# A change to a kernel

A Trainium2 kernel in raw Bass for eight cores. Each change is traced through the code before it is run; then its result is given, and at the end why.

## The inputs

The reference program's inputs, by name, type and shape, before any split over the cores:

~~~text
x: float32 [16, 128, 256]
ctx_2048: float32 [16, 128, 256]
mask_BxS2_bk0: bool [16, 128]
L0_attn_ln_g: float32 [256]
L0_attn_ln_b: float32 [256]
L0_attn_Wq: float32 [256, 256]
L0_attn_bq: float32 [256]
L0_attn_Wk: float32 [256, 256]
L0_attn_bk: float32 [256]
L0_attn_Wv: float32 [256, 256]
L0_attn_bv: float32 [256]
L0_attn_Wo: float32 [256, 256]
L0_attn_bo: float32 [256]
L0_xattn_norm_w: float32 [256]
L0_xattn_wq: float32 [256, 256]
L0_xattn_wk: float32 [256, 256]
L0_xattn_wv: float32 [256, 256]
L0_xattn_wo: float32 [256, 256]
L0_xattn_wg: float32 [256, 256]
L0_ffn_gate_w: float32 [8, 256]
L0_ffn_wd: float32 [8, 64, 256]
L0_ffn_bd: float32 [8, 64]
L0_ffn_wu: float32 [8, 256, 64]
L0_ffn_bu: float32 [8, 256]
L0_ffn_ws_d: float32 [64, 256]
L0_ffn_bs_d: float32 [64]
L0_ffn_ws_u: float32 [256, 64]
L0_ffn_bs_u: float32 [256]
~~~

## The kernel

This version passes the check below. Parts that the changes do not touch are left out, as marked.

~~~python
import concourse.bass as bass
from concourse import mybir
from contextlib import ExitStack
F32 = mybir.dt.float32
BF16 = mybir.dt.bfloat16
U8 = mybir.dt.uint8
ALU = mybir.AluOpType
ACT = mybir.ActivationFunctionType
AX = mybir.AxisListType
CORES = 8
BATCH = 16
NB = BATCH // CORES
P = 128
D = 256
KC = D // P
NH = 16
DH = D // NH
NR = 4
NJ = 2
HJ = NH // NJ
NE = 8
BD = 64
EC = NE * BD // P
HALF = KC * P
SCALE = DH ** -0.5
BIG = -1.0e30
EPS_LN = 1e-5
EPS_RMS = 1e-6
def decoder_layer(nc, x, ctx_in, mask_rows_in, mask_cols_in, cols_in, rows_in, wa_in, wo_a_in, wb_in, wdn_in,
                  wup_in, wsu_in, bsd_in, out):
    es = ExitStack()
    with es:
        def sb(name, shape, dt=F32):
            return es.enter_context(nc.sbuf_tensor(name, shape, dt))
        def sem(name):
            return es.enter_context(nc.semaphore(name))
        def each(name, shape, dt=F32):
            return [sb(f"{name}{b}", shape, dt) for b in range(NB)]
        def sems(names):
            return [[sem(f"{n}{b}") for b in range(NB)] for n in names.split()]
        identf = sb("identf", [P, P])
        identb = sb("identb", [P, P], BF16)
        ones = sb("ones", [P, P])
        warm_bf = sb("warm_bf", [P, P], BF16)
        neg_half = sb("neg_half", [P, 2])
        causal = sb("causal", [P, P], BF16)
        head_row = sb("head_row", [P, HJ, P], BF16)
        parity = sb("parity", [P, 2])
        other = sb("other", [P, 2])
        other_big = sb("other_big", [P, 2])
        expert_row = sb("expert_row", [P, EC, P], BF16)
        wa = sb("wa", [P, 3, KC, D])
        wo_a = sb("wo_a", [P, KC, D])
        wb = sb("wb", [P, 5, KC, D])
        wdn = sb("wdn", [P, KC, NE * BD + BD + NE])
        wup = sb("wup", [P, EC, D])
# ... lines 57 to 71 left out
        key_bias = sb("key_bias", [P, NB])
        mask_t = each("mask_t", [P, 2, P])
        x_in, xn, x_bo = (each(n, [P, D]) for n in ("x_in", "xn", "x_bo"))
        c_t = sb("c_t", [P, NB, KC, P])
        t1, t2, t3 = (each(n, [P, KC, P]) for n in ("t1_", "t2_", "t3_"))
        q_a, q_b = (each(n, [P, KC, 2, P]) for n in ("q_a", "q_b"))
        k_a, k_b = (each(n, [P, KC, P]) for n in ("k_a", "k_b"))
        q_m, k_m = (each(n, [P, 2, KC, P], BF16) for n in ("q_m", "k_m"))
        v_a, v_b = (each(n, [P, NH // 2, 3, DH]) for n in ("v_a", "v_b"))
        den_a = sb("den_a", [P, 3, DH])
        den_b = each("den_b", [P, 3, DH])
        nm = each("nm", [P, NJ, HJ], BF16)
        nmt = each("nmt", [P, NJ, P], BF16)
        e = each("e", [P, NR, KC, 2, P])
        rec = each("rec", [P, HALF])
        o_t = each("o_t", [P, KC, P])
        y_a, y_b, z_b, gate, x1, xr, x2, x2_b, o_out = (each(n, [P, D]) for n in (
            "y_a", "y_b", "z_b", "gate", "x1_", "xr", "x2_", "x2_b", "o_out"))
        st_x, st_a, st_b, st_c = (each(n, [P, 6]) for n in ("st_x", "st_a", "st_b", "st_c"))
        mv_x, mv_a, mv_b, mv_c = (each(n, [P, 2]) for n in ("mv_x", "mv_a", "mv_b", "mv_c"))
        ve_x, ve_b, ve_c, rs_x, rs_b, rs_c = (each(n, [P, 1]) for n in ("ve_x", "ve_b", "ve_c", "rs_x", "rs_b", "rs_c"))
        ve_a, rs_a = (each(n, [P, 2]) for n in ("ve_a", "rs_a"))
        warm = sb("warm", [P, 1])
        lg, top8, is_above, is_second, count, taken, chosen, side, comb = (
            each(n, [P, NE]) for n in "lg top8 is_above is_second count taken chosen side comb".split())
        gap, above = (each(n, [P, 1]) for n in ("gap", "above"))
        rth = each("rth", [P, 3])
        comb4 = each("comb4", [P, 1 + 3, NE], BF16)
        comb4_t = each("comb4_t", [P, P], BF16)
        h, hc = (each(n, [P, EC, P]) for n in ("h", "hc"))
        hs = each("hs", [P, P])
        S = es.enter_context(nc.psum_tensor("S", [P, NR, KC, 2, P], F32))
        GA, GB = ([es.enter_context(nc.psum_tensor(f"{n}{b}", [P, 512], F32)) for b in range(NB)] for n in ("GA", "GB"))
        (vec_ld, mask_ld, c_ld, wqk_ld, wv_ld, woa_ld, rows_ld, wkv_ld, wqg_ld, wob_ld, wdn_ld, wup_ld,
         wsu_ld, bsd_ld) = (sem(n) for n in "vec_ld mask_ld c_ld wqk_ld wv_ld woa_ld rows_ld wkv_ld wqg_ld "
                            "wob_ld wdn_ld wup_ld wsu_ld bsd_ld".split())
        x_ld, = sems("x_ld")
        out_st = sem("out_st")
        (warm_ok, fill_ok, ident_ok, pattern_ok, bias_ok, keys_ok) = (
            sem(n) for n in "warm_ok fill_ok ident_ok pattern_ok bias_ok keys_ok".split())
        (max_mm, nm_ok, mt_mm, mt_sb, s_mm, e_ok, sum_mm, att_mm, o_ok, wo_mm) = sems(
            "max_mm nm_ok mt_mm mt_sb s_mm e_ok sum_mm att_mm o_ok wo_mm")
        (vex_ok, rsx_ok, xn_ok, xbo_ok, t1_mm, t1_sb, qka_mm, qka0_sb, qka1_sb, va_mm, va_sb, em_ok, vea_ok, rsa_ok,
         xr_ok) = sems("vex_ok rsx_ok xn_ok xbo_ok t1_mm t1_sb qka_mm qka0_sb qka1_sb va_mm va_sb em_ok vea_ok rsa_ok "
                       "xr_ok")
        (kb_mm, kb_sb, vb_mm, vb_sb, den_ok, km_ok, t2_mm, t2_sb, qb_mm, qm_ok, qb0_sb, qb1_sb, gate_mm, gate_ok, veb_ok, rsb_ok,
         x2_ok, x2b_ok) = sems("kb_mm kb_sb vb_mm vb_sb den_ok km_ok t2_mm t2_sb qb_mm qm_ok qb0_sb qb1_sb gate_mm gate_ok "
                               "veb_ok rsb_ok x2_ok x2b_ok")
        (t3_mm, t3_sb, lg_mm, lg_sb, h_mm, h_ok, hs_mm, hs_ok, gap_ok, rth_ok, comb_ok, ct_mm, ct_sb, ce_mm, hc_ok,
         up_mm, vec_ok, rsc_ok, out_ok) = sems(
             "t3_mm t3_sb lg_mm lg_sb h_mm h_ok hs_mm hs_ok gap_ok rth_ok comb_ok ct_mm ct_sb ce_mm hc_ok "
             "up_mm vec_ok rsc_ok out_ok")
        def job(n, j):
            return n * NJ + j + 1
        def chunks(t):
            return t.rearrange("p (c t) -> p c t", c=KC)
        def bank(r):
            return S[:, r, :, :, :].rearrange("p c a k -> p (c a k)")
        def up_bank(b):
            return (GA[0], bank(3))[b][:, 0:D]
        def spread_bank(b):
            return (GB[0], bank(1))[b]
        def flat(t):
            return t.rearrange("p c t -> p (c t)")
        def pairs(t):
            return t.rearrange("p (h a d) -> p h a d", a=2, d=DH)
        block = es.enter_context(nc.Block())
        @block.sync
        def _(sp):
            def load(dst, src, loaded):
                sp.dma_start(dst, src).then_inc(loaded, 16)
            load(x_in[0][:, :], x[0], x_ld[0])
# ... lines 144 to 147 left out
            load(wb[:, 2:4], wb_in[:, 2:4], wkv_ld)
            load(mask_u8[:, :, :].rearrange("p b k -> p (b k)"), mask_rows_in.to_broadcast([P, NB * P]), mask_ld)
            load(maskc_u8[:, :], mask_cols_in, mask_ld)
            load(wo_a[:, :, :], wo_a_in, woa_ld)
            load(row_bc[:, :, :].rearrange("p a n -> p (a n)"), rows_in.to_broadcast([P, 3 * D]), rows_ld)
            load(wb[:, 0:2], wb_in[:, 0:2], wqg_ld)
            load(wb[:, 4], wb_in[:, 4], wob_ld)
# ... lines 155 to 163 left out
        def _(pool):
            gp = nc.gpsimd
            def rstd(b, ve, rs, ve_ok, rs_ok):
                pool.wait_ge(ve_ok[b], 1)
                gp.tensor_tensor(rs[b][:, :], ve[b][:, :], neg_half[:, 0:rs[b].shape[1]], ALU.pow).then_inc(rs_ok[b], 1)
            def residual_a(b):
                if b == 0:
                    pool.wait_ge(rows_ld, 16)
                pool.wait_ge(xn_ok[b], 1)
                gp.tensor_tensor(x_bo[b][:, :], x_in[b][:, :], row_bc[:, 0, :], ALU.add).then_inc(xbo_ok[b], 1)
            def residual_c(b):
                pool.wait_ge(x2_ok[b], 1)
                gp.tensor_tensor(x2_b[b][:, :], x2[b][:, :], row_bc[:, 1, :], ALU.add).then_inc(x2b_ok[b], 1)
            def counted_keys(b):
                if b == 0:
                    pool.wait_ge(keys_ok, 1)
                gp.tensor_tensor(den_b[b][:, 0::2, :], den_a[:, 0::2, :],
                                 counted[:, b:b + 1].unsqueeze(1).to_broadcast([P, 2, DH]), ALU.mult).then_inc(den_ok[b], 1)
            def drop_later_keys(b, j):
                pool.wait_ge(e_ok[b], job(0, j))
                weights = e[b][:, 2 * j:2 * j + 2, :, :, :].rearrange("p r c a q -> p (r c a) q")
                gp.affine_select(out=weights, in_=weights, compare_op=ALU.is_ge, fill=0.0, base=0, pattern=[[0, HJ], [1, P]],
                                 channel_multiplier=-1).then_inc(em_ok[b], 1)
            gp.memset(identf[:, :], 0.0)
            gp.memset(identb[:, :], 0.0).then_inc(ident_ok, 1)
            pool.wait_ge(ident_ok, 1)
            for ident in (identf, identb):
                last = gp.affine_select(out=ident[:, :], in_=ident[:, :], compare_op=ALU.not_equal, fill=1.0,
                                        base=0, pattern=[[-1, P]], channel_multiplier=1)
            last.then_inc(ident_ok, 1)
            gp.memset(causal[:, :], 0.0)
            gp.memset(head_row[:, :, :], 1.0).then_inc(pattern_ok, 1)
            pool.wait_ge(fill_ok, 1)
            rstd(0, ve_x, rs_x, vex_ok, rsx_ok)
            pool.wait_ge(pattern_ok, 1)
            gp.affine_select(out=causal[:, :], in_=causal[:, :], compare_op=ALU.is_ge, fill=BIG,
                             base=0, pattern=[[-1, P]], channel_multiplier=1)
            gp.affine_select(out=head_row[:, :, :], in_=head_row[:, :, :], compare_op=ALU.is_equal, fill=0.0,
                             base=0, pattern=[[1, HJ], [0, P]], channel_multiplier=-1).then_inc(pattern_ok, 1)
            rstd(1, ve_x, rs_x, vex_ok, rsx_ok)
            for b in range(NB):
                gp.memset(v_a[b][:, :, 1, :], 0.0)
                gp.memset(v_b[b][:, :, 1, :], 0.0)
                gp.memset(den_b[b][:, 1, :], 0.0).then_inc(den_ok[b], 1)
            gp.memset(expert_row[:, :, :], 0.0).then_inc(pattern_ok, 1)
            for part in range(1 + 3):
                pool.wait_ge(pattern_ok, 3 + part)
                view = expert_row[:, :, :].rearrange("e j (a b) -> e j a b", a=2)
                gp.affine_select(out=view, in_=view, compare_op=ALU.not_equal, fill=0.5, base=NE * part,
                                 pattern=[[2, EC], [1, 2], [0, BD]], channel_multiplier=-1).then_inc(pattern_ok, 1)
            drop_later_keys(0, 0)
            drop_later_keys(0, 1)
            counted_keys(0)
            counted_keys(1)
            residual_a(0)
            residual_a(1)
# ... lines 220 to 226 left out
            residual_c(1)
            rstd(0, ve_c, rs_c, vec_ok, rsc_ok)
            rstd(1, ve_c, rs_c, vec_ok, rsc_ok)
        @block.scalar
        def _(act):
            ac = nc.scalar
            act.dma_start(vecs[:, :], cols_in).then_inc(vec_ld, 16)
            act.wait_ge(fill_ok, 1)
            ac.activation(warm[:, :], neg_half[:, 0:1], ACT.Exp)
            act.wait_ge(vec_ld, 16)
            def normed_a(b):
                act.wait_ge(t1_mm[b], 1)
                ac.activation(t1[b][:, 0, :], GA[b][:, 0:P], ACT.Identity, scale=g_col[:, 0:1],
                              bias=b_col[:, 0:1]).then_inc(t1_sb[b], 1)
            def queries_keys_a(b):
                if b == 0:
                    act.wait_ge(bias_ok, 1)
                act.wait_ge(qka_mm[b], 1)
                for a in range(2):
                    ac.activation(q_a[b][:, 0, a, :], GB[b][:, 0:P], ACT.Identity, scale=parity[:, a:a + 1],
                                  bias=bq_par[:, 0, a:a + 1])
                ac.activation(k_a[b][:, 0, :], GB[b][:, P:2 * P], ACT.Identity, bias=bk_col[:, 0:1]).then_inc(qka0_sb[b], 1)
            def values_b(b):
                if b == 0:
                    act.wait_ge(keys_ok, 1)
                act.wait_ge(vb_mm[b], 1)
                ac.activation(v_b[b][:, :, 0::2, :], pairs((bank(1), GA[0])[b][:, 0:D]), ACT.Copy,
                              scale=valid[:, b:b + 1]).then_inc(vb_sb[b], 1)
            def keys_b(b):
                act.wait_ge(kb_mm[b], 1)
                ac.activation(flat(k_b[b][:, :, :]), (bank(0), GA[1])[b][:, 0:HALF], ACT.Copy).then_inc(kb_sb[b], 1)
            def turned_maxima(n, b, j):
                act.wait_ge(mt_mm[b], job(n, j))
                ac.activation(nmt[b][0:HJ, j, :], S[0:HJ, 2 * j, 0, 0, 0:P // 2].bitcast(BF16), ACT.Copy).then_inc(mt_sb[b], 1)
            def weights(n, b, j):
                act.wait_ge(s_mm[b], job(n, j))
                ac.activation(e[b][:, 2 * j:2 * j + 2, :, :, :].rearrange("p r c a q -> p (r c a q)"),
                              S[:, 2 * j:2 * j + 2, :, :, :].rearrange("p r c a q -> p (r c a q)"), ACT.Exp,
                              scale=SCALE, bias=(0.0, key_bias[:, b:b + 1])[n]).then_inc(e_ok[b], 1)
            def normed_b(b):
                act.wait_ge(t2_mm[b], 1)
                ac.activation(t2[b][:, 0, :], GA[b][:, 0:P], ACT.Copy, scale=nw_col[:, 0:1]).then_inc(t2_sb[b], 1)
            def queries_b(b):
                act.wait_ge(qb_mm[b], 1)
                for a in range(2):
                    last = ac.activation(q_m[b][:, a, 0, :], GB[b][:, 0:P], ACT.Identity,
                                         scale=parity[:, a:a + 1], bias=other[:, a:a + 1])
                last.then_inc(qm_ok[b], 1)
                for a in range(2):
                    last = ac.activation(q_b[b][:, 0, a, :], GB[b][:, 0:P], ACT.Copy, scale=parity[:, a:a + 1])
                last.then_inc(qb0_sb[b], 1)
            def gate_b(b):
                act.wait_ge(gate_mm[b], 1)
                ac.activation(gate[b][:, :], GA[b][:, 0:D], ACT.Tanh, scale=0.5).then_inc(gate_ok[b], 1)
            def share_of_two(b):
                act.wait_ge(gap_ok[b], 1)
                ac.activation(rth[b][:, 0:1], gap[b][:, :], ACT.Tanh, scale=0.5).then_inc(rth_ok[b], 1)
            def turned_x2():
                act.wait_ge(t3_mm[1], 1)
                ac.activation(t3[1][:, 0, :], GA[1][:, 0:P], ACT.Copy).then_inc(t3_sb[1], 1)
            def shared_inner(b):
                if b == 0:
                    act.wait_ge(bsd_ld, 16)
                act.wait_ge(hs_mm[b], 1)
                ac.activation(hs[b][0:BD, :], GB[b][0:BD, 0:P], ACT.Gelu, bias=bsd_col[:, :]).then_inc(hs_ok[b], 1)
            def inner(b):
                act.wait_ge(h_mm[b], 1)
                for j in range(EC):
                    last = ac.activation(h[b][:, j, :], GA[b][:, j * P:(j + 1) * P], ACT.Gelu, bias=bd_col[:, j:j + 1])
                last.then_inc(h_ok[b], 1)
            normed_a(0)
            queries_keys_a(0)
            normed_a(1)
            queries_keys_a(1)
            turned_maxima(0, 0, 0)
            turned_maxima(0, 0, 1)
            weights(0, 0, 0)
            weights(0, 0, 1)
            turned_maxima(0, 1, 0)
            turned_maxima(0, 1, 1)
            weights(0, 1, 0)
            weights(0, 1, 1)
            normed_b(0)
            keys_b(0)
            queries_b(0)
            values_b(0)
            gate_b(0)
            turned_maxima(1, 0, 0)
            keys_b(1)
            turned_maxima(1, 0, 1)
            values_b(1)
            weights(1, 0, 0)
            normed_b(1)
            weights(1, 0, 1)
            queries_b(1)
            gate_b(1)
            turned_maxima(1, 1, 0)
            turned_maxima(1, 1, 1)
            weights(1, 1, 0)
            weights(1, 1, 1)
            ac.activation(warm[:, :], neg_half[:, 0:1], ACT.Gelu)
            share_of_two(0)
            shared_inner(0)
            inner(0)
# ... lines 331 to 335 left out
        def _(dve):
            v = nc.vector
            def statistics(b, y, st, mv, ve, ve_ok, rms=False):
                v.bn_stats(st[b][:, :], y[b][:, :])
                dve.drain()
                v.bn_aggr(mv[b][:, :], st[b][:, :])
                dve.drain()
                last = v.tensor_scalar(ve[b][:, 0:1], mv[b][:, 1:2], EPS_LN, None, ALU.add)
                if rms:
                    last = v.tensor_scalar(ve[b][:, 1:2], mv[b][:, 1:2], 1.0 + EPS_RMS, EPS_RMS * EPS_LN, ALU.mult, ALU.add)
                last.then_inc(ve_ok[b], 1)
            def normed(b, dst, y, mv, rs, i=0):
                return v.tensor_scalar(dst[b][:, :], y[b][:, :], mv[b][:, 0:1], rs[b][:, i:i + 1], ALU.subtract, ALU.mult)
            def statistics_x(b):
                dve.wait_ge(x_ld[b], 16)
                statistics(b, x_in, st_x, mv_x, ve_x, vex_ok)
            def norm_x(b):
                dve.wait_ge(rsx_ok[b], 1)
                normed(b, xn, x_in, mv_x, rs_x).then_inc(xn_ok[b], 1)
            def normed_a(b):
                dve.wait_ge(t1_mm[b], 1)
                v.tensor_scalar(t1[b][:, 1, :], GB[b][:, 0:P], g_col[:, 1:2], b_col[:, 1:2], ALU.mult,
                                ALU.add).then_inc(t1_sb[b], 1)
            def queries_keys_a(b):
                dve.wait_ge(qka_mm[b], 2)
                for a in range(2):
                    v.tensor_scalar(q_a[b][:, 1, a, :], GA[b][:, 0:P], parity[:, a:a + 1], bq_par[:, 1, a:a + 1], ALU.mult, ALU.add)
                v.tensor_scalar(k_a[b][:, 1, :], GA[b][:, P:2 * P], bk_col[:, 1:2], None, ALU.add).then_inc(qka1_sb[b], 1)
            def normed_b(b):
                dve.wait_ge(t2_mm[b], 1)
                v.tensor_scalar(t2[b][:, 1, :], GB[b][:, 0:P], nw_col[:, 1:2], None, ALU.mult).then_inc(t2_sb[b], 1)
            def queries_b(b):
                dve.wait_ge(qb_mm[b], 2)
                for a in range(2):
                    last = v.tensor_scalar(q_m[b][:, a, 1, :], GA[b][:, 0:P], parity[:, a:a + 1], other[:, a:a + 1],
                                           ALU.mult, ALU.add)
                last.then_inc(qm_ok[b], 1)
                for a in range(2):
                    last = v.tensor_scalar(q_b[b][:, 1, a, :], GA[b][:, 0:P], parity[:, a:a + 1], None, ALU.mult)
                last.then_inc(qb1_sb[b], 1)
            def values_a(b):
                if b == 0:
                    dve.wait_ge(rows_ld, 16)
                dve.wait_ge(va_mm[b], 1)
                v.tensor_tensor(v_a[b][:, :, 0::2, :], pairs(GA[b][:, 0:D]), pairs(row_bc[:, 2, :]), ALU.add).then_inc(va_sb[b], 1)
            def maxima(n, b, j):
                dve.wait_ge(max_mm[b], job(n, j))
                v.tensor_reduce(nm[b][:, j, :], S[:, 2 * j:2 * j + 2, :, :, :].rearrange("p r c a k -> p (r c a) k"),
                                op=ALU.max, axis=AX.X, negate=True).then_inc(nm_ok[b], 1)
            def attended(n, b):
                dve.wait_ge(sum_mm[b], n + 1)
                v.reciprocal(rec[b][:, :], GA[b][:, 0:HALF])
                dve.drain()
                dve.wait_ge(att_mm[b], n + 1)
                v.tensor_tensor(flat(o_t[b][:, :, :]), GB[b][:, 0:HALF], rec[b][:, :], ALU.mult).then_inc(o_ok[b], 1)
            def add_a(b):
                dve.wait_ge(xbo_ok[b], 1)
                dve.wait_ge(wo_mm[b], 1)
                v.tensor_tensor(y_a[b][:, :], GB[b][:, 0:D], x_bo[b][:, :], ALU.add)
                dve.drain()
                statistics(b, y_a, st_a, mv_a, ve_a, vea_ok, rms=True)
            def norm_a(b):
                dve.wait_ge(rsa_ok[b], 1)
                normed(b, xr, y_a, mv_a, rs_a, 1).then_inc(xr_ok[b], 1)
                normed(b, x1, y_a, mv_a, rs_a, 0)
            def masked_keys_b(b):
                dve.wait_ge(kb_sb[b], 1)
                for a in range(2):
                    last = v.scalar_tensor_tensor(out=k_m[b][:, a, :, :], in0=k_b[b][:, :, :], scalar=parity[:, a:a + 1],
                                                  in1=mask_t[b][:, a, :].unsqueeze(1).to_broadcast([P, KC, P]),
                                                  op0=ALU.mult, op1=ALU.add)
                last.then_inc(km_ok[b], 1)
            def add_b(b):
                dve.wait_ge(gate_ok[b], 1)
                dve.wait_ge(wo_mm[b], 2)
                v.scalar_tensor_tensor(out=z_b[b][:, :], in0=gate[b][:, :], scalar=1.0, in1=GB[b][:, 0:D],
                                       op0=ALU.add, op1=ALU.mult)
                dve.drain()
                v.scalar_tensor_tensor(out=y_b[b][:, :], in0=z_b[b][:, :], scalar=0.5, in1=x1[b][:, :],
                                       op0=ALU.mult, op1=ALU.add)
                dve.drain()
                statistics(b, y_b, st_b, mv_b, ve_b, veb_ok)
            def norm_b(b):
                dve.wait_ge(rsb_ok[b], 1)
                normed(b, x2, y_b, mv_b, rs_b).then_inc(x2_ok[b], 1)
            def turned_x2(b):
                dve.wait_ge(t3_mm[b], 1)
                if b == 0:
                    v.tensor_copy(t3[b][:, 0, :], GA[b][:, 0:P]).then_inc(t3_sb[b], 1)
                v.tensor_copy(t3[b][:, 1, :], GB[b][:, 0:P]).then_inc(t3_sb[b], 1)
            def logits(b):
                dve.wait_ge(lg_mm[b], 1)
                v.tensor_copy(lg[b][:, :], bank(1)[:, 0:NE]).then_inc(lg_sb[b], 1)
            def router_gap(b):
                dve.drain()
                v.max(top8[b][:, :], lg[b][:, :])
                largest, second = top8[b][:, 0:1], top8[b][:, 1:2]
                dve.drain()
                v.tensor_tensor(gap[b][:, :], largest, second, ALU.subtract).then_inc(gap_ok[b], 1)
                v.tensor_scalar(is_second[b][:, :], lg[b][:, :], second, None, ALU.is_equal)
                v.tensor_tensor(above[b][:, :], largest, second, ALU.is_gt)
                v.tensor_scalar(is_above[b][:, :], lg[b][:, :], second, None, ALU.is_gt)
# ... lines 438 to 456 left out
            def turned_weights(b):
                dve.wait_ge(ct_mm[b], 1)
                v.tensor_copy(comb4_t[b][0:4 * NE, :], bank(2)[0:4 * NE, 0:P // 2].bitcast(BF16)).then_inc(ct_sb[b], 1)
                v.tensor_scalar(hs[b][BD:BD + NE, :], bank(2)[0:NE, P // 2:P // 2 + P], 0.5, None, ALU.mult).then_inc(ct_sb[b], 1)
            def weighted(b):
                dve.wait_ge(h_ok[b], 1)
                dve.wait_ge(ce_mm[b], 1)
                for half in range(2):
                    v.tensor_tensor(flat(hc[b][:, 2 * half:2 * half + 2, :]), flat(h[b][:, 2 * half:2 * half + 2, :]),
                                    spread_bank(b)[:, 2 * half * P:(2 * half + 2) * P], ALU.mult).then_inc(hc_ok[b], 1)
            def statistics_c(b):
                dve.wait_ge(up_mm[b], 1)
                statistics(b, [up_bank(0), up_bank(1)], st_c, mv_c, ve_c, vec_ok)
            def norm_c(b):
                dve.wait_ge(rsc_ok[b], 1)
                normed(b, o_out, [up_bank(0), up_bank(1)], mv_c, rs_c).then_inc(out_ok[b], 1)
            def masks():
# ... lines 474 to 477 left out
                dve.drain()
                v.tensor_reduce(mask_any[:, :], mask_f[:, :, :], op=ALU.max, axis=AX.X)
                dve.drain()
                v.tensor_scalar(none_valid[:, :], mask_any[:, :], -1.0, 1.0, ALU.mult, ALU.add)
# ... lines 482 to 485 left out
                dve.drain()
                v.tensor_scalar(key_bias[:, :], counted[:, :], -BIG, BIG, ALU.mult, ALU.add).then_inc(keys_ok, 1)
                for b in range(NB):
                    for a in range(2):
                        v.tensor_scalar(mask_t[b][:, a, :], mask_f[:, b, :], other_big[:, a:a + 1], None, ALU.mult)
                dve.drain()
            v.memset(warm_bf[:, :], 1.0).then_inc(warm_ok, 1)
            v.memset(neg_half[:, :], -0.5)
            v.memset(ones[:, :], 1.0)
            v.memset(den_a[:, 0::2, :], 1.0)
            v.memset(den_a[:, 1, :], 0.0)
            for b in range(NB):
                v.memset(nmt[b][:, :, :], 0.0)
                v.memset(comb4_t[b][:, :], 0.0)
                last = v.memset(hs[b][:, :], 0.0)
            last.then_inc(fill_ok, 1)
            dve.wait_ge(ident_ok, 2)
            v.reduce_sum(parity[:, :], identf[:, :].rearrange("p (r a d) -> p a r d", a=2, d=DH), axis=AX.XY)
            statistics_x(0)
            norm_x(0)
            v.tensor_scalar(other[:, :], parity[:, :], -1.0, 1.0, ALU.mult, ALU.add)
            dve.wait_ge(vec_ld, 16)
            for k in range(KC):
                last = v.tensor_scalar(bq_par[:, k, :], parity[:, :], bq_col[:, k:k + 1], None, ALU.mult)
            last.then_inc(bias_ok, 1)
            normed_a(0)
            statistics_x(1)
# ... lines 513 to 562 left out
        def _(pe):
            mm = nc.tensor.matmul
            def project_t(dst, w, src, m):
                for k in range(KC):
                    last = mm(dst, w[:, k, m * P:(m + 1) * P], src[:, k, :], start=(k == 0), stop=(k == KC - 1))
                return last
            def project(dst, src, w):
                for k in range(KC):
                    last = mm(dst, src[:, k, :], w[:, k, :], start=(k == 0), stop=(k == KC - 1))
                return last
            def turn(banks, src):
                for k, dst in enumerate(banks):
                    last = nc.tensor.transpose(dst[:, 0:P], src[:, k * P:(k + 1) * P], identf[:, :])
                return last
            def high(t):
                return t.bitcast(BF16)[:, 1::2]
            def keep_clock(r, n):
                for _ in range(n):
                    mm(bank(r).rearrange("p (n k) -> p n k", k=P), warm_bf[:, :],
                       warm_bf[:, :].unsqueeze(1).to_broadcast([P, 4, P]), start=True, stop=True)
            def turn_x(b):
                pe.wait_ge(xn_ok[b], 1)
                turn((GA[b], GB[b]), xn[b]).then_inc(t1_mm[b], 1)
            def query_key_a(b, c):
                pe.wait_ge(t1_sb[b], 2)
                if b == 0:
                    pe.wait_ge(wqk_ld, 16)
                dst = (GB, GA)[c][b]
                project_t(dst[:, 0:P], wa[:, 0], t1[b], c)
                project_t(dst[:, P:2 * P], wa[:, 1], t1[b], c).then_inc(qka_mm[b], 1)
            def value_a(b):
                pe.wait_ge(qka1_sb[b], 1)
                if b == 0:
                    pe.wait_ge(wv_ld, 16)
                project(GA[b][:, 0:D], t1[b], wa[:, 2]).then_inc(va_mm[b], 1)
            def maxima_a(b, j):
                if j == 0:
                    if b == 0:
                        pe.wait_ge(pattern_ok, 2)
                    pe.wait_ge(qka0_sb[b], 1)
                    pe.wait_ge(qka1_sb[b], 1)
                if b == 1:
                    pe.wait_ge(e_ok[0], job(0, j))
                for r in (2 * j, 2 * j + 1):
                    mm(S[:, r, :, :, :].rearrange("p c a k -> p (c a) k"), identb[:, :],
                       causal[:, :].unsqueeze(1).to_broadcast([P, 4, P]), start=True, stop=False, skip_group_check=True)
                for c in range(KC):
                    for a in range(2):
                        for r in (2 * j, 2 * j + 1):
                            g = slice(32 * r, 32 * r + 32)
                            last = mm(S[:, r, c, a, :], high(q_a[b][g, c, a, :]), high(k_a[b][g, c, :]),
                                      start=False, stop=True, skip_group_check=True)
                last.then_inc(max_mm[b], 1)
            def turn_maxima(n, b, j):
                pe.wait_ge(nm_ok[b], job(n, j))
                nc.tensor.transpose(S[0:HJ, 2 * j, 0, 0, 0:P // 2].bitcast(BF16), nm[b][:, j, :], identb[:, :]).then_inc(mt_mm[b], 1)
            def scores(n, b, j):
                q, k = ((q_a, k_a), (q_b, k_b))[n]
                if n == 1:
                    pe.wait_ge(qb0_sb[b], 1)
                    pe.wait_ge(qb1_sb[b], 1)
                pe.wait_ge(mt_sb[b], job(n, j))
                for i, r in enumerate((2 * j, 2 * j + 1)):
                    for c in range(KC):
                        for a in range(2):
                            mm(S[:, r, c, a, :], head_row[:, 4 * i + 2 * c + a, :], nmt[b][:, j, :],
                               start=(c == 0 and a == 0), stop=False, skip_group_check=True)
                for c in range(KC):
                    for r in (2 * j, 2 * j + 1):
                        g = slice(32 * r, 32 * r + 32)
                        last = mm(S[:, r, c, :, :], k[b][g, c, :], q[b][g, c, :, :], start=False, stop=True,
                                  skip_group_check=True)
                last.then_inc(s_mm[b], 1)
            def attend(n, b):
                v_, den = ((v_a, den_a), (v_b, den_b[b]))[n]
                for a in range(2):
                    for r in range(NR):
                        last = mm(chunks(GA[b][32 * r:32 * r + 32, 0:HALF]), den[:, a:a + 2, :].rearrange("p a d -> p (a d)"),
                                  e[b][:, r, :, a, :], start=(a == 0), stop=(a == 1))
                last.then_inc(sum_mm[b], 1)
                for c in range(KC):
                    for a in range(2):
                        for r in range(NR):
                            last = mm(GB[b][32 * r:32 * r + 32, c * P:(c + 1) * P],
                                      v_[b][:, NR * c + r, a:a + 2, :].rearrange("p a d -> p (a d)"), e[b][:, r, c, a, :],
                                      start=(a == 0), stop=(a == 1))
                last.then_inc(att_mm[b], 1)
            def attend_a(b):
                pe.wait_ge(em_ok[b], NJ)
                pe.wait_ge(den_ok[b], 1)
                pe.wait_ge(va_sb[b], 1)
                attend(0, b)
            def out_a(b):
                pe.wait_ge(o_ok[b], 1)
                project(GB[b][:, 0:D], o_t[b], wo_a).then_inc(wo_mm[b], 1)
            def key_b(b):
                if b == 0:
                    pe.wait_ge(wkv_ld, 16)
                    pe.wait_ge(c_ld, 16)
                    pe.wait_ge(e_ok[1], job(0, 0))
                else:
                    pe.wait_ge(o_ok[1], 1)
                for c in range(KC):
                    last = project_t((bank(0), GA[1])[b][:, c * P:(c + 1) * P], wb[:, 2], c_t[:, b], c)
                last.then_inc(kb_mm[b], 1)
            def value_b(b):
                if b == 1:
                    pe.wait_ge(gate_ok[0], 1)
                project((bank(1), GA[0])[b][:, 0:D], c_t[:, b], wb[:, 3]).then_inc(vb_mm[b], 1)
            def turn_xr(b):
                if b == 1:
                    pe.wait_ge(kb_sb[1], 1)
                pe.wait_ge(xr_ok[b], 1)
                turn((GA[b], GB[b]), xr[b]).then_inc(t2_mm[b], 1)
            def query_b(b):
                if b == 0:
                    pe.wait_ge(wqg_ld, 16)
                pe.wait_ge(t2_sb[b], 2)
                for c, dst in enumerate((GB[b], GA[b])):
                    project_t(dst[:, 0:P], wb[:, 0], t2[b], c).then_inc(qb_mm[b], 1)
            def gate_b(b):
                pe.wait_ge(qb1_sb[b], 1)
                project(GA[b][:, 0:D], t2[b], wb[:, 1]).then_inc(gate_mm[b], 1)
            def maxima_b(b, j):
                if j == 0:
                    pe.wait_ge(qm_ok[b], 2)
                    pe.wait_ge(km_ok[b], 1)
                    if b == 0:
                        pe.wait_ge(kb_sb[0], 1)
                        pe.wait_ge(vb_sb[0], 1)
                pe.wait_ge(e_ok[1 - b], job(b, j))
                for c in range(KC):
                    for a in range(2):
                        for r in (2 * j, 2 * j + 1):
                            g = slice(32 * r, 32 * r + 32)
                            last = mm(S[:, r, c, a, :], q_m[b][g, a, c, :], k_m[b][g, a, c, :], start=True, stop=True,
                                      skip_group_check=True)
                last.then_inc(max_mm[b], 1)
            def attend_b(b):
                pe.wait_ge(e_ok[b], job(1, NJ - 1))
                pe.wait_ge(den_ok[b], 2)
                pe.wait_ge(gate_ok[b], 1)
                if b == 0:
                    pe.wait_ge(vb_sb[1], 1)
                attend(1, b)
            def out_b(b):
                if b == 0:
                    pe.wait_ge(wob_ld, 16)
                pe.wait_ge(o_ok[b], 2)
                project(GB[b][:, 0:D], o_t[b], wb[:, 4]).then_inc(wo_mm[b], 1)
            def turn_x2(b):
                pe.wait_ge(x2_ok[b], 1)
                turn((GA[b], GB[b]), x2[b]).then_inc(t3_mm[b], 1)
            def logits(b):
                if b == 0:
                    pe.wait_ge(wdn_ld, 16)
                else:
                    pe.wait_ge(lg_sb[0], 1)
                pe.wait_ge(t3_sb[b], 2)
                project(bank(1)[:, 0:NE], t3[b], wdn[:, :, NE * BD + BD:]).then_inc(lg_mm[b], 1)
            def down(b, part):
                for j in part:
                    for k in range(KC):
                        last = mm(GA[b][:, j * P:(j + 1) * P], wdn[:, k, j * P:(j + 1) * P], t3[b][:, k, :],
                                  start=(k == 0), stop=(k == KC - 1))
                if j == EC - 1:
                    last.then_inc(h_mm[b], 1)
            def shared_down(b):
                for k in range(KC):
                    last = mm(GB[b][0:BD, 0:P], wdn[:, k, NE * BD:NE * BD + BD], t3[b][:, k, :],
                              start=(k == 0), stop=(k == KC - 1))
                last.then_inc(hs_mm[b], 1)
            def turn_comb(b):
                if b == 0:
                    pe.wait_ge(e_ok[1], job(1, 1))
                else:
                    pe.wait_ge(ct_sb[0], 2)
                pe.wait_ge(comb_ok[b], 1)
                nc.tensor.transpose(bank(2)[0:NE, P // 2:P // 2 + P], comb[b][:, :], identf[:, :])
                nc.tensor.transpose(bank(2)[0:4 * NE, 0:P // 2].bitcast(BF16), comb4[b][:, :, :].rearrange("p a e -> p (a e)"),
                                    identb[:, :]).then_inc(ct_mm[b], 1)
            def spread(b):
                if b == 0:
                    pe.wait_ge(pattern_ok, 7)
                if b == 0:
                    pe.wait_ge(hs_ok[0], 1)
                pe.wait_ge(ct_sb[b], 1)
                for j in range(EC):
                    last = mm(spread_bank(b)[:, j * P:(j + 1) * P], expert_row[:, j, :], comb4_t[b][:, :], start=True, stop=True)
                last.then_inc(ce_mm[b], 1)
            def up_shared(b):
                if b == 0:
                    pe.wait_ge(wsu_ld, 16)
                pe.wait_ge(ct_sb[b], 2)
                pe.wait_ge(hs_ok[b], 1)
                mm(up_bank(b), hs[b][:, :], wsu[:, :], start=False, stop=False)
            def residual_c(b):
                pe.wait_ge(x2b_ok[b], 1)
                if b == 0:
                    pe.wait_ge(h_ok[0], 1)
                mm(up_bank(b), identf[:, :], x2_b[b][:, :], start=True, stop=False)
            def up(b, j):
                if b == 0:
                    pe.wait_ge(wup_ld, 16)
                pe.wait_ge(hc_ok[b], j // 2 + 1)
                last = mm(up_bank(b), hc[b][:, j, :], wup[:, j, :], start=False, stop=(j == EC - 1))
                if j == EC - 1:
                    last.then_inc(up_mm[b], 1)
            pe.wait_ge(warm_ok, 1)
            keep_clock(3, 10)
            pe.wait_ge(ident_ok, 2)
            turn_x(0)
            keep_clock(3, 2)
            query_key_a(0, 0)
            query_key_a(0, 1)
            turn_x(1)
            query_key_a(1, 0)
            maxima_a(0, 0)
            query_key_a(1, 1)
            maxima_a(0, 1)
            value_a(0)
            turn_maxima(0, 0, 0)
            value_a(1)
            scores(0, 0, 0)
            turn_maxima(0, 0, 1)
            keep_clock(3, 2)
            scores(0, 0, 1)
            maxima_a(1, 0)
            maxima_a(1, 1)
            turn_maxima(0, 1, 0)
            attend_a(0)
            scores(0, 1, 0)
            turn_maxima(0, 1, 1)
            out_a(0)
            scores(0, 1, 1)
            key_b(0)
            turn_xr(0)
            value_b(0)
            query_b(0)
            attend_a(1)
            maxima_b(0, 0)
            maxima_b(0, 1)
            gate_b(0)
            out_a(1)
            turn_maxima(1, 0, 0)
            key_b(1)
            scores(1, 0, 0)
            turn_maxima(1, 0, 1)
            value_b(1)
            turn_xr(1)
            scores(1, 0, 1)
            query_b(1)
            attend_b(0)
            maxima_b(1, 0)
            maxima_b(1, 1)
            gate_b(1)
            turn_maxima(1, 1, 0)
            keep_clock(1, 2)
            scores(1, 1, 0)
            out_b(0)
            turn_maxima(1, 1, 1)
            keep_clock(3, 2)
            scores(1, 1, 1)
            pe.wait_ge(e_ok[1], job(1, 0))
            keep_clock(0, 2)
            turn_x2(0)
            keep_clock(0, 2)
            logits(0)
            attend_b(1)
            shared_down(0)
            down(0, (0, 1))
            out_b(1)
            down(0, (2, 3))
            turn_comb(0)
            keep_clock(0, 6)
            spread(0)
            residual_c(0)
# ... lines 840 to 854 left out
def kernel(x, ctx_2048, mask_BxS2_bk0, L0_attn_ln_g, L0_attn_ln_b, L0_attn_Wq, L0_attn_bq, L0_attn_Wk,
# ... lines 856 to 861 left out
    A = np.asarray
    def k_rows(*ws):
        w = np.concatenate(ws, axis=1)
        return w.reshape(-1, P, w.shape[1]).transpose(1, 0, 2)
    def matrices(*ws):
        return np.stack([k_rows(w) for w in ws], axis=1)
    def columns(*vs):
        return np.concatenate([A(v).reshape(-1, P) for v in vs]).T
    wd, wu, mask = A(L0_ffn_wd), A(L0_ffn_wu), A(mask_BxS2_bk0)
    split = [
        ("x", A(x).reshape(CORES, NB, P, D)),
        ("ctx", A(ctx_2048).reshape(CORES, NB, P, KC, P).transpose(0, 4, 1, 3, 2)),
        ("mask_rows", mask.reshape(CORES, 1, NB * P)),
        ("mask_cols", mask.reshape(CORES, NB, P).transpose(0, 2, 1)),
    ]
# ... lines 877 to 889 left out
    for name, a in split + repeated:
        own = [np.ascontiguousarray(part) for part in a] if name in dict(split) else [np.ascontiguousarray(a)] * CORES
        for in_map, part in zip(in_maps, own):
            in_map[f"in_{name}"] = part
        args.append(nc.dram_tensor(f"in_{name}", own[0].shape, mybir.dt.from_np(own[0].dtype), kind="ExternalInput").ap())
    out = nc.dram_tensor("out", (NB, P, D), F32, kind="ExternalOutput").ap()
# ... lines 896 to 899 left out
~~~

## The check

Each version is built for the chip and then run in the instruction-level simulator with its race detector on. The run must end, and the outputs must be finite and agree with the reference within bounds. A version can fail by a data race, a semaphore race, a deadlock, NaN or inf, wrong values, a read of memory that it has not written, or a refusal by the build. The simulator fills memory that was never written with NaN and refuses most reads of bytes that still belong to an earlier tile.

## Change 1, to the kernel above

~~~diff
--- before.py
+++ after.py
@@ -18,6 +18,7 @@
 NR = 4
 NJ = 2
 HJ = NH // NJ
+HP = HJ // 2
 NE = 8
 BD = 64
 EC = NE * BD // P
@@ -44,7 +45,8 @@
         warm_bf = sb("warm_bf", [P, P], BF16)
         neg_half = sb("neg_half", [P, 2])
         causal = sb("causal", [P, P], BF16)
-        head_row = sb("head_row", [P, HJ, P], BF16)
+        head_row = sb("head_row", [P, HP, P], BF16)
+        head_of = sb("head_of", [P, HP])
         parity = sb("parity", [P, 2])
         other = sb("other", [P, 2])
         other_big = sb("other_big", [P, 2])
@@ -80,8 +82,8 @@
         v_a, v_b = (each(n, [P, NH // 2, 3, DH]) for n in ("v_a", "v_b"))
         den_a = sb("den_a", [P, 3, DH])
         den_b = each("den_b", [P, 3, DH])
-        nm = each("nm", [P, NJ, HJ], BF16)
-        nmt = each("nmt", [P, NJ, P], BF16)
+        nm = each("nm", [P, NJ, 2, 32], BF16)
+        nmt = each("nmt", [P, P], BF16)
         e = each("e", [P, NR, KC, 2, P])
         rec = each("rec", [P, HALF])
         o_t = each("o_t", [P, KC, P])
@@ -107,8 +109,8 @@
                             "wob_ld wdn_ld wup_ld wsu_ld bsd_ld".split())
         x_ld, = sems("x_ld")
         out_st = sem("out_st")
-        (warm_ok, fill_ok, ident_ok, pattern_ok, bias_ok, keys_ok) = (
-            sem(n) for n in "warm_ok fill_ok ident_ok pattern_ok bias_ok keys_ok".split())
+        (warm_ok, fill_ok, ident_ok, pattern_ok, bias_ok, keys_ok, head_ok, head_row_ok) = (
+            sem(n) for n in "warm_ok fill_ok ident_ok pattern_ok bias_ok keys_ok head_ok head_row_ok".split())
         (max_mm, nm_ok, mt_mm, mt_sb, s_mm, e_ok, sum_mm, att_mm, o_ok, wo_mm) = sems(
             "max_mm nm_ok mt_mm mt_sb s_mm e_ok sum_mm att_mm o_ok wo_mm")
         (vex_ok, rsx_ok, xn_ok, xbo_ok, t1_mm, t1_sb, qka_mm, qka0_sb, qka1_sb, va_mm, va_sb, em_ok, vea_ok, rsa_ok,
@@ -131,6 +133,10 @@
             return (GA[0], bank(3))[b][:, 0:D]
         def spread_bank(b):
             return (GB[0], bank(1))[b]
+        def half(j):
+            return slice(j * P // 2, (j + 1) * P // 2)
+        def turned(b, j):
+            return GB[b][half(j), 0:P // 2].bitcast(BF16)
         def flat(t):
             return t.rearrange("p c t -> p (c t)")
         def pairs(t):
@@ -191,15 +197,12 @@
                 last = gp.affine_select(out=ident[:, :], in_=ident[:, :], compare_op=ALU.not_equal, fill=1.0,
                                         base=0, pattern=[[-1, P]], channel_multiplier=1)
             last.then_inc(ident_ok, 1)
-            gp.memset(causal[:, :], 0.0)
-            gp.memset(head_row[:, :, :], 1.0).then_inc(pattern_ok, 1)
+            gp.memset(causal[:, :], 0.0).then_inc(pattern_ok, 1)
             pool.wait_ge(fill_ok, 1)
             rstd(0, ve_x, rs_x, vex_ok, rsx_ok)
             pool.wait_ge(pattern_ok, 1)
             gp.affine_select(out=causal[:, :], in_=causal[:, :], compare_op=ALU.is_ge, fill=BIG,
-                             base=0, pattern=[[-1, P]], channel_multiplier=1)
-            gp.affine_select(out=head_row[:, :, :], in_=head_row[:, :, :], compare_op=ALU.is_equal, fill=0.0,
-                             base=0, pattern=[[1, HJ], [0, P]], channel_multiplier=-1).then_inc(pattern_ok, 1)
+                             base=0, pattern=[[-1, P]], channel_multiplier=1).then_inc(pattern_ok, 1)
             rstd(1, ve_x, rs_x, vex_ok, rsx_ok)
             for b in range(NB):
                 gp.memset(v_a[b][:, :, 1, :], 0.0)
@@ -233,6 +236,8 @@
             act.dma_start(vecs[:, :], cols_in).then_inc(vec_ld, 16)
             act.wait_ge(fill_ok, 1)
             ac.activation(warm[:, :], neg_half[:, 0:1], ACT.Exp)
+            act.wait_ge(head_ok, 1)
+            ac.activation(head_row[:, :, :], head_of[:, :].unsqueeze(2).to_broadcast([P, HP, P]), ACT.Copy).then_inc(head_row_ok, 1)
             act.wait_ge(vec_ld, 16)
             def normed_a(b):
                 act.wait_ge(t1_mm[b], 1)
@@ -257,7 +262,7 @@
                 ac.activation(flat(k_b[b][:, :, :]), (bank(0), GA[1])[b][:, 0:HALF], ACT.Copy).then_inc(kb_sb[b], 1)
             def turned_maxima(n, b, j):
                 act.wait_ge(mt_mm[b], job(n, j))
-                ac.activation(nmt[b][0:HJ, j, :], S[0:HJ, 2 * j, 0, 0, 0:P // 2].bitcast(BF16), ACT.Copy).then_inc(mt_sb[b], 1)
+                ac.activation(nmt[b][half(j), :], turned(b, j), ACT.Copy).then_inc(mt_sb[b], 1)
             def weights(n, b, j):
                 act.wait_ge(s_mm[b], job(n, j))
                 ac.activation(e[b][:, 2 * j:2 * j + 2, :, :, :].rearrange("p r c a q -> p (r c a q)"),
@@ -312,12 +317,12 @@
             values_b(0)
             gate_b(0)
             turned_maxima(1, 0, 0)
+            turned_maxima(1, 0, 1)
+            weights(1, 0, 0)
             keys_b(1)
-            turned_maxima(1, 0, 1)
-            values_b(1)
-            weights(1, 0, 0)
             normed_b(1)
             weights(1, 0, 1)
+            values_b(1)
             queries_b(1)
             gate_b(1)
             turned_maxima(1, 1, 0)
@@ -380,7 +385,7 @@
                 v.tensor_tensor(v_a[b][:, :, 0::2, :], pairs(GA[b][:, 0:D]), pairs(row_bc[:, 2, :]), ALU.add).then_inc(va_sb[b], 1)
             def maxima(n, b, j):
                 dve.wait_ge(max_mm[b], job(n, j))
-                v.tensor_reduce(nm[b][:, j, :], S[:, 2 * j:2 * j + 2, :, :, :].rearrange("p r c a k -> p (r c a) k"),
+                v.tensor_reduce(nm[b][:, j, :, 0:HP], S[:, 2 * j:2 * j + 2, :, :, :].rearrange("p r c a k -> p r (c a) k"),
                                 op=ALU.max, axis=AX.X, negate=True).then_inc(nm_ok[b], 1)
             def attended(n, b):
                 dve.wait_ge(sum_mm[b], n + 1)
@@ -495,11 +500,13 @@
             v.memset(den_a[:, 0::2, :], 1.0)
             v.memset(den_a[:, 1, :], 0.0)
             for b in range(NB):
-                v.memset(nmt[b][:, :, :], 0.0)
+                v.memset(nm[b][:, :, :, :], 0.0)
                 v.memset(comb4_t[b][:, :], 0.0)
                 last = v.memset(hs[b][:, :], 0.0)
             last.then_inc(fill_ok, 1)
             dve.wait_ge(ident_ok, 2)
+            v.reduce_sum(head_of[:, :], identf[:, :].rearrange("p (r h) -> p h r", h=32)[:, 0:HP, :],
+                         axis=AX.X).then_inc(head_ok, 1)
             v.reduce_sum(parity[:, :], identf[:, :].rearrange("p (r a d) -> p a r d", a=2, d=DH), axis=AX.XY)
             statistics_x(0)
             norm_x(0)
@@ -615,22 +622,28 @@
                 last.then_inc(max_mm[b], 1)
             def turn_maxima(n, b, j):
                 pe.wait_ge(nm_ok[b], job(n, j))
-                nc.tensor.transpose(S[0:HJ, 2 * j, 0, 0, 0:P // 2].bitcast(BF16), nm[b][:, j, :], identb[:, :]).then_inc(mt_mm[b], 1)
+                if n == 1:
+                    pe.wait_ge(qb0_sb[b], 1)
+                nc.tensor.transpose(turned(b, j), nm[b][:, j, :, :].rearrange("p i h -> p (i h)"),
+                                    identb[:, :]).then_inc(mt_mm[b], 1)
             def scores(n, b, j):
                 q, k = ((q_a, k_a), (q_b, k_b))[n]
+                pe.wait_ge(nm_ok[b], job(n, j))
                 if n == 1:
                     pe.wait_ge(qb0_sb[b], 1)
                     pe.wait_ge(qb1_sb[b], 1)
-                pe.wait_ge(mt_sb[b], job(n, j))
-                for i, r in enumerate((2 * j, 2 * j + 1)):
-                    for c in range(KC):
-                        for a in range(2):
-                            mm(S[:, r, c, a, :], head_row[:, 4 * i + 2 * c + a, :], nmt[b][:, j, :],
-                               start=(c == 0 and a == 0), stop=False, skip_group_check=True)
                 for c in range(KC):
                     for r in (2 * j, 2 * j + 1):
                         g = slice(32 * r, 32 * r + 32)
-                        last = mm(S[:, r, c, :, :], k[b][g, c, :], q[b][g, c, :, :], start=False, stop=True,
+                        mm(S[:, r, c, :, :], k[b][g, c, :], q[b][g, c, :, :], start=(c == 0), stop=False,
+                           skip_group_check=True)
+                pe.wait_ge(mt_sb[b], job(n, j))
+                if n == 0 and b == 0 and j == 0:
+                    pe.wait_ge(head_row_ok, 1)
+                for h in range(HP):
+                    for r in (2 * j, 2 * j + 1):
+                        g = slice(32 * r, 32 * r + 32)
+                        last = mm(S[:, r, h // 2, h % 2, :], head_row[g, h, :], nmt[b][g, :], start=False, stop=True,
                                   skip_group_check=True)
                 last.then_inc(s_mm[b], 1)
             def attend(n, b):
@@ -782,16 +795,15 @@
             maxima_a(0, 1)
             value_a(0)
             turn_maxima(0, 0, 0)
-            value_a(1)
             scores(0, 0, 0)
             turn_maxima(0, 0, 1)
-            keep_clock(3, 2)
             scores(0, 0, 1)
+            value_a(1)
             maxima_a(1, 0)
             maxima_a(1, 1)
             turn_maxima(0, 1, 0)
+            scores(0, 1, 0)
             attend_a(0)
-            scores(0, 1, 0)
             turn_maxima(0, 1, 1)
             out_a(0)
             scores(0, 1, 1)
@@ -805,23 +817,21 @@
             gate_b(0)
             out_a(1)
             turn_maxima(1, 0, 0)
-            key_b(1)
             scores(1, 0, 0)
             turn_maxima(1, 0, 1)
+            scores(1, 0, 1)
+            key_b(1)
+            turn_xr(1)
             value_b(1)
-            turn_xr(1)
-            scores(1, 0, 1)
             query_b(1)
             attend_b(0)
             maxima_b(1, 0)
             maxima_b(1, 1)
             gate_b(1)
             turn_maxima(1, 1, 0)
-            keep_clock(1, 2)
             scores(1, 1, 0)
             out_b(0)
             turn_maxima(1, 1, 1)
-            keep_clock(3, 2)
             scores(1, 1, 1)
             pe.wait_ge(e_ok[1], job(1, 0))
             keep_clock(0, 2)
~~~

### Trace

1. Diff in order.
 - HP = 4.
 - `head_row` shrinks to [P,4,P]; new `head_of` [P,4].
 - `nm` becomes [P,2,2,32] and `nmt` [P,P].
 - New semaphores `head_ok`, `head_row_ok`.
 - New `half(j)` and `turned(b, j)`, a bf16 view of GB[b] rows 64j..64j+63, fp32 columns 0:64.
 - Pool: the `head_row` memset and select go; the `pattern_ok` increments move to causal.
 - ACT: builds `head_row`; `turned_maxima` reads GB; the order around `keys_b(1)`/`values_b(1)` changes.
 - DVE: `maxima` output layout; `nm` memset replaces the `nmt` memset; `head_of` reduce.
 - PE: transpose into GB[b]; `scores` does q·k first, then maxima with K=32; PE order changes; three `keep_clock` calls go.

2. Pool counts. `causal` memset gives `pattern_ok` 1, `wait_ge(pattern_ok, 1)` follows, its select gives 2, the `expert_row` memset 3. The four parts wait 3, 4, 5, 6 and end at 7. `maxima_a` waits 2 (causal), `spread` waits 7. The counts agree with the kept waits.

3. `head_row` contents. DVE waits `ident_ok` 2, then sums `identf` viewed as "p (r h) -> p h r" over h = 0..3: head_of[p,h] is 1 where p % 32 == h. The input is [P,4,4], the output [P,4]. ACT waits `head_ok` 1 and copies it with a broadcast into all [P,4,P]. PE waits `head_row_ok` 1 before the first maxima matmul, and later readers sit behind that on the same queue. Could ACT's earlier stop deadlock? The DVE lines before `head_ok` wait only for `ident_ok`, and Pool reaches that without ACT. No cycle.

4. Maxima layout. `maxima` reads [P,2,4,128] and writes nm[:, j, i, 0:4], [P,2,4]. Columns 4..31 come from the `nm` memset, issued earlier on the strict-FIFO DVE queue, long before `nm_ok`. The transpose takes [128,64] to [64,128] bf16; column 32i+h goes to partition 64j+32i+h = 32r+h with r = 2j+i. For j=0: rows 0..3 and 32..35; for j=1: 64..67 and 96..99. Output start 64 with 64 columns is a valid column position. Input and output are both bf16, and 128 elements at unit step fill whole words.

5. `nmt` without its memset: is a row read unwritten? ACT writes `nmt[b][half(j), :]`, all 64 rows, both ends starting at partition 64j. `scores` with j reads g for r = 2j, 2j+1, exactly those rows, after `mt_sb` reaches job(n,j). Rows beyond h=3 are zeros from `nm`. For n=1, ACT overwrites after `mt_mm` job(1,j), which follows the n=0 matmuls on PE, where matmuls complete in program order; ACT itself also waited for their `s_mm`. Nothing is unwritten.

6. `scores` arithmetic. S[:, r] is 2·2·128 = 512 fp32, one bank. c=0, start=True writes columns 0..255 and clears the bank's bits. c=1, start=False finds clear bits and overwrites 256..511, as the Trainium skill's PSUM page states. Then h = 0,1,2,3 writes (c,a) = (0,0),(0,1),(1,0),(1,1), adding onto set bits; this matches the "(c a)" reduce order. Middle trip h=2: head_row[32r+2, 2, k]=1 times nmt[32r+2, q], giving -max of q for every key k, the right orientation.

7. Row tiles. The PSUM page warns that different row tiles into one bank × quadrant collide. In every new matmul group g is 32r..32r+31 and the bank is r, so each bank sees one row tile throughout both parts of `scores`. Nothing collides.

8. Starting q·k before `mt_sb`: does DVE still read these banks? `pe.wait_ge(nm_ok[b], job(n, j))` stands ahead of it; that reduce is the last reader. The transposed maxima no longer live in S, so ACT's read of them is not overwritten.

9. GB[b] for n=0. Its former contents, chunk 0 of queries and keys, are read by ACT up to `qka0_sb[b]`. `maxima_a` waits for that before the transpose. The next writer of GB[0] is `attend_a(0)`, behind `em_ok[0]` 2, hence both `e_ok`, hence both `mt_sb`. For b=1 the same chain protects `attend_a(1)`; between the two transposes PE writes only GA[0]/GB[0] and S.

10. GB[b] for n=1. `query_b` writes chunk 0 there. ACT reads it for `q_m`, then `q_b`, and increments `qb0_sb[b]`; `turn_maxima` waits for that. DVE's `queries_b` reads GA, and its `normed_b` read of GB ended before `t2_sb` 2. Later `attend_b(b)` waits `e_ok[b]` 4. At b=1, `out_b(0)` between the transposes uses GB[0], not GB[1]. Could the j=1 transpose meet ACT's read for j=0? `scores` for j=0 waited `mt_sb`; the quadrants differ as well.

11. First reordered part. `scores(0,0,0)` needs ACT past `queries_keys_a(1)`, which waits `qka_mm[1]` 1; `query_key_a(1, 0)` is already issued. `value_a(1)` waits `qka1_sb[1]` and writes GA[1]; `attend_a(1)` still waits `va_sb[1]`. `scores(0,1,0)` before `attend_a(0)`: ACT reaches `turned_maxima(0,1,0)` after `weights(0,0,1)`, independent of attend. ACT then stops for `mt_mm[1]` 2 while `attend_a(0)` needs only Pool and `va_sb[0]`. It proceeds.

12. Second reordered part. PE: turn, scores, turn, scores for (1,0), then `key_b(1)`, `turn_xr(1)`, `value_b(1)`, `query_b(1)`. ACT: turned 0, turned 1, weights 0, `keys_b(1)`, `normed_b(1)`, weights 1, `values_b(1)`, `queries_b(1)`.
 - `scores(1,0,1)` needs `mt_sb[0]` 4, from ACT's second item.
 - `turn_xr(1)` needs `kb_sb[1]`; ACT gets there after `s_mm[0]` 3, already issued.
 - `value_b(1)` needs `gate_ok[0]`, earlier on ACT.
 - `query_b(1)` needs `t2_sb[1]` 2, from `normed_b(1)` on ACT and on DVE.
 - `attend_b(0)` needs `e_ok[0]` 4 and `vb_sb[1]`; ACT reaches both.
 No PE/ACT cycle.

13. The DVE call order lies in lines left out. A `values_a(1)` before `maxima(0,0,1)`, or a `masked_keys_b(1)` before `maxima(1,0,1)`, would now block PE. The printed lines do not show that order, and no hunk touches it; this remains a residual risk.

14. Removed `keep_clock` calls wrote scratch in banks 3 and 1 and carried no wait. Remaining calls are untouched. `half` inside `weighted` is a local loop name and does not disturb `half(j)`. SBUF use shrinks.

15. Weighing. No fault follows from the printed lines. The riskiest new access is the n=1 transpose into GB[b] over projected queries; `pe.wait_ge(qb0_sb[b], 1)` closes it. The hidden DVE order against the moved `value_a(1)` and `key_b(1)` is the main doubt, as a deadlock. The forecast is a pass.

Verdict before the run: it passes the check (chance of passing: 84 in 100).

### Result

The version passed the check.

## Why change 1 passed

A near version failed with a data race:

~~~text
PsumBankConflict: PSUM bank conflict (core 0): PE WRITE(S) and the earlier PE WRITE(S) both use PSUM bank 2, partitions 0-31, and nothing orders them: the earlier instruction is PE instruction #71 and engine PE is only synchronized with PE instructions through #68. PSUM collision: two Tensor Engine matmuls from different row tiles (stationary operands at SBUF partitions 64 and 0, tiling mode 32x128) write the same PSUM bank quadrant (partitions 0-127 and 0-127) without ordering. The PE array runs different row tiles of one tiling mode concurrently; on trn2 this is NRT error 1004 (PSUM_COLLISION) at 4 or more fp32 columns per matmul and silently wrong sums at 1-2 columns.
[cut]
~~~

From that version to this one (the hunks that bear on the fault; 4 others are left out):

~~~diff
--- before.py
+++ after.py
@@ -47,4 +47,5 @@
         causal = sb("causal", [P, P], BF16)
         head_row = sb("head_row", [P, HP, P], BF16)
+        head_of = sb("head_of", [P, HP])
         parity = sb("parity", [P, 2])
         other = sb("other", [P, 2])
@@ -83,5 +84,5 @@
         den_b = each("den_b", [P, 3, DH])
         nm = each("nm", [P, NJ, 2, 32], BF16)
-        nmt = each("nmt", [P, NJ, P], BF16)
+        nmt = each("nmt", [P, P], BF16)
         e = each("e", [P, NR, KC, 2, P])
         rec = each("rec", [P, HALF])
@@ -133,6 +134,8 @@
         def spread_bank(b):
             return (GB[0], bank(1))[b]
-        def turned(b):
-            return GB[b][0:64, 0:P // 2].bitcast(BF16)
+        def half(j):
+            return slice(j * P // 2, (j + 1) * P // 2)
+        def turned(b, j):
+            return GB[b][half(j), 0:P // 2].bitcast(BF16)
         def flat(t):
             return t.rearrange("p c t -> p (c t)")
@@ -240,4 +237,6 @@
             act.wait_ge(fill_ok, 1)
             ac.activation(warm[:, :], neg_half[:, 0:1], ACT.Exp)
+            act.wait_ge(head_ok, 1)
+            ac.activation(head_row[:, :, :], head_of[:, :].unsqueeze(2).to_broadcast([P, HP, P]), ACT.Copy).then_inc(head_row_ok, 1)
             act.wait_ge(vec_ld, 16)
             def normed_a(b):
@@ -264,5 +263,5 @@
             def turned_maxima(n, b, j):
                 act.wait_ge(mt_mm[b], job(n, j))
-                ac.activation(nmt[b][0:64, j, :], turned(b), ACT.Copy).then_inc(mt_sb[b], 1)
+                ac.activation(nmt[b][half(j), :], turned(b, j), ACT.Copy).then_inc(mt_sb[b], 1)
             def weights(n, b, j):
                 act.wait_ge(s_mm[b], job(n, j))
@@ -319,10 +318,10 @@
             gate_b(0)
             turned_maxima(1, 0, 0)
+            turned_maxima(1, 0, 1)
+            weights(1, 0, 0)
             keys_b(1)
-            turned_maxima(1, 0, 1)
-            values_b(1)
-            weights(1, 0, 0)
             normed_b(1)
             weights(1, 0, 1)
+            values_b(1)
             queries_b(1)
             gate_b(1)
@@ -507,4 +506,6 @@
             last.then_inc(fill_ok, 1)
             dve.wait_ge(ident_ok, 2)
+            v.reduce_sum(head_of[:, :], identf[:, :].rearrange("p (r h) -> p h r", h=32)[:, 0:HP, :],
+                         axis=AX.X).then_inc(head_ok, 1)
             v.reduce_sum(parity[:, :], identf[:, :].rearrange("p (r a d) -> p a r d", a=2, d=DH), axis=AX.XY)
             statistics_x(0)
@@ -624,5 +625,5 @@
                 if n == 1:
                     pe.wait_ge(qb0_sb[b], 1)
-                nc.tensor.transpose(turned(b), nm[b][:, j, :, :].rearrange("p i h -> p (i h)"),
+                nc.tensor.transpose(turned(b, j), nm[b][:, j, :, :].rearrange("p i h -> p (i h)"),
                                     identb[:, :]).then_inc(mt_mm[b], 1)
             def scores(n, b, j):
@@ -639,9 +640,9 @@
                 pe.wait_ge(mt_sb[b], job(n, j))
                 if n == 0 and b == 0 and j == 0:
-                    pe.wait_ge(pattern_ok, 3)
+                    pe.wait_ge(head_row_ok, 1)
                 for h in range(HP):
-                    for i, r in enumerate((2 * j, 2 * j + 1)):
-                        g = slice(32 * i, 32 * i + 32)
-                        last = mm(S[:, r, h // 2, h % 2, :], head_row[g, h, :], nmt[b][g, j, :], start=False, stop=True,
+                    for r in (2 * j, 2 * j + 1):
+                        g = slice(32 * r, 32 * r + 32)
+                        last = mm(S[:, r, h // 2, h % 2, :], head_row[g, h, :], nmt[b][g, :], start=False, stop=True,
                                   skip_group_check=True)
                 last.then_inc(s_mm[b], 1)
~~~

The change could most easily break at the maxima matmuls that follow q·k into the same S bank. q·k for r reads `k[b][g, c, :]` at partitions 32r. The version that passed keeps `g = slice(32 * r, 32 * r + 32)` for `head_row[g, h, :]` and `nmt[b][g, :]` too, so each bank r meets one row tile.

The near version used `slice(32 * i, 32 * i + 32)`. At j=0, i equals r. At j=1, bank 2 got q·k from partition 64 and maxima from partition 0, and bank 3 got 96 and 32. The message reports bank 2 with stationary operands at 64 and 0, likely a q·k matmul of r=2 against the first maxima matmul after it. The rule is in the message and on the PSUM page: different row tiles of one tiling mode may not write one bank and quadrant unordered.

Rows 64 to 127 are filled by `turned(b, j)`, the copy to `nmt[b][half(j), :]`, and `head_of`, which repeats every 32 partitions.

The near version's ACT order also put `keys_b(1)` before `turned_maxima(1, 0, 1)`. Beside the PE order of the version that passed, where `key_b(1)` follows `scores(1, 0, 1)`, those two queues would wait on each other. The PE order of the near version is not printed, so whether it had that cycle is open; the passing pair of orders has none.

On a chip. No chip run of this version is shown, and a pass in the simulator leaves that open.

The trace in hindsight. The forecast was right. Step 7 decided it: group g starts at 32r and the bank is r, which is exactly the property the near version lacked at j=1. Steps 4 and 5 support it: the rows 32r+h are written before they are read, for both j. Step 12 rules out the ACT/PE cycle that the near version's ACT order would make beside this PE order. Step 13 rested on left-out DVE lines and said so; its two conditional cycles are correct, and the pass settles that neither order occurs. Step 9's chain for b=1 also uses Pool calls that are left out. Step 15 names the transpose into GB as the riskiest access, while the near run shows the row tiles of step 7 were the sharper one.

To carry over. When small-K matmuls with different operands accumulate into one PSUM bank, list for each loop trip the start partition of both stationary operands beside the bank, the second value of j included. When PE calls are reordered, replay the ACT order against them.
